# A change to a kernel

A Trainium2 kernel in Tile for eight cores. Each change is traced through the code before it is run; then its result is given, and at the end why.

## The inputs

From the reference program:

~~~python
kernel_name = 'mk_flamingo_gated_d1_seqx_r4_610644'
~~~

The reference program's inputs, by name, type and shape, before any split over the cores:

~~~text
x: bfloat16 [1, 2048, 256]
ctx_1024: bfloat16 [1, 1601, 256]
g_xattn: bfloat16 [1]
g_ffn: bfloat16 [1]
L0_xattn_Wq: bfloat16 [256, 32]
L0_xattn_bq: bfloat16 [32]
L0_xattn_Wk: bfloat16 [256, 32]
L0_xattn_bk: bfloat16 [32]
L0_xattn_Wv: bfloat16 [256, 32]
L0_xattn_bv: bfloat16 [32]
L0_xattn_Wo: bfloat16 [32, 256]
L0_xattn_bo: bfloat16 [256]
L0_ffn_router_w: bfloat16 [256, 8]
L0_ffn_router_b: bfloat16 [8]
L0_ffn_w1: bfloat16 [8, 256, 1024]
L0_ffn_b1: bfloat16 [8, 1024]
L0_ffn_w2: bfloat16 [8, 1024, 256]
L0_ffn_b2: bfloat16 [8, 256]
~~~

## The kernel

This version passes the check below.

~~~python
import concourse.bass as bass
import concourse.tile as tile
from concourse import mybir
from concourse.dve_ops import TENSOR_ADD_SAT
from concourse.masks import make_identity
from concourse.kernels.custom_comms.mesh import tile_mesh_allgather_device, tile_mesh_alltoall_device
F32 = mybir.dt.float32
BF16 = mybir.dt.bfloat16
ACTF = mybir.ActivationFunctionType
ALU = mybir.AluOpType
AX = mybir.AxisListType
ENG = mybir.EngineType
S = 2048
SK = 1601
D = 256
NT = 13
E = 8
DFF = 1024
TOPK = 512
SCALE = 1.0 / (32.0 ** 0.5)
GROUPS = [list(range(8))]
NPASS = 6
SUM_LO, SUM_HI = 1e-20, 1e20
LOCAL = 577
KW = [128, 128, 128, 128, 128, 65]
KWJ = [128, 128, 128, 128, 65] + [128] * 8
def input_shard_spec():
    return {"x": (None, ("core_a", "core_b", "hbm"), None)}
def kernel(tc, ins, outs):
    nc = tc.nc
    out = outs[0]
    ins = {k: v[:] for k, v in ins.items()}
    x = ins["x"][0]
    ctx = ins["ctx_1024"][0]
    with tc.sbuf_pool(name="const", bufs=1) as cp, \
            tc.sbuf_pool(name="work", bufs=2) as wp, \
            tc.manual_schedule(engines={ENG.PE, ENG.Activation, ENG.DVE, ENG.SP, ENG.Pool}):
        body(tc, nc, ins, out, x, ctx, cp, wp)
def body(tc, nc, ins, out, x, ctx, cp, wp):
    with tc.psum_pool(name="ps_h", bufs=2) as ps_h, \
            tc.psum_pool(name="ps_o", bufs=1) as ps_o, \
            tc.psum_pool(name="ps_m", bufs=1) as ps_m:
        x_sb = cp.tile([128, 2, D], BF16, name="x_sb")
        c_sb = cp.tile([128, 6, D], BF16, name="c_sb")
        wqkv = cp.tile([128, 3, 2, 32], BF16, name="wqkv")
        brow = cp.tile([1, 2, 32], BF16, name="brow")
        bvb = cp.tile([128, 32], BF16, name="bvb")
        wo = cp.tile([33, D], BF16, name="wo")
        gl = cp.tile([128, 2], BF16, name="gl")
        wr_b = cp.tile([128, 2, E], BF16, name="wr_b")
        rb_b = cp.tile([128, E], BF16, name="rb_b")
        b1n = cp.tile([64, 128], BF16, name="b1n")
        b2 = cp.tile([E, D], BF16, name="b2")
        warm = cp.tile([128, 1], F32, name="warm")
        dummy = cp.tile([128, 512], BF16, name="dummy")
        idb = cp.tile([128, 128], BF16, name="idb")
        mask = cp.tile([128, 8, 128], BF16, name="mask")
        def make_mask(name, off):
            m8 = cp.tile([128, 8], BF16, name=name)
            nc.gpsimd.memset(m8[:], 1.0)
            pat = [[-32, 2], [-4, 4]]
            v = m8[:].rearrange("p (a b) -> p a b", a=2)
            nc.gpsimd.affine_select(out=v, in_=v, pattern=pat, compare_op=ALU.is_ge, fill=0.0, base=-1 - off, channel_multiplier=1)
            pat = [[32, 2], [4, 4]]
            nc.gpsimd.affine_select(out=v, in_=v, pattern=pat, compare_op=ALU.is_ge, fill=0.0, base=4 + off, channel_multiplier=-1)
            return m8
        make_identity(nc, idb[:])
        m8 = make_mask("m8", 0)
        nc.gpsimd.dma_start(out=brow[:, 0], in_=ins["L0_xattn_bq"].unsqueeze(0))
        nc.gpsimd.dma_start(out=brow[:, 1], in_=ins["L0_xattn_bk"].unsqueeze(0))
        nc.vector.memset(warm[:], 0.0)
        nc.vector.memset(dummy[:], 0.0)
        wqa = cp.tile([128, 2, 2, 4, 32], BF16, name="wqa")
        nc.vector.memset(wqa[:], 0.0)
        rows = cp.tile([1, 2, 4, 32], BF16, name="rows")
        nc.vector.memset(rows[:], 0.0)
        nc.vector.memset(rows[:, 1, :, 0:1], 1.0)
        qpad = cp.tile([128, 4, 32], BF16, name="qpad")
        nc.vector.memset(qpad[:], 0.0)
        ones = cp.tile([128, 128], BF16, name="ones")
        nc.vector.memset(ones[:], 1.0)
        vas = [cp.tile([128, n, 8, 5], BF16, name=f"va{i}") for i, n in enumerate((4, 1))]
        for v in vas:
            nc.vector.memset(v[:], 1.0)
        kvo = cp.tile([128, 168], BF16, name="kvo")
        nc.vector.memset(kvo[:, 128:168], 1.0)
        kvg = cp.tile([128, 8, 168], BF16, name="kvg")
        ev = cp.tile([128, 8, 2], F32, name="ev")
        tha = cp.tile([128, 8, 2], F32, name="tha")
        ya = cp.tile([128, 8, D], BF16, name="ya")
        yc = cp.tile([128, 8, D], BF16, name="yc")
        opened = tc.collective(replica_groups=GROUPS, shared_outs=[kvg[:], ev[:], tha[:], ya[:], yc[:]], sems=6)
        cc = opened.__enter__()
        def gather(i, dst, src, pattern):
            cc.remote_dma_broadcast_einops(dst, src, remote_sem=cc.sems[i], repeat=pattern)
            cc.wait_inc(cc.sems[i], 16, acquire=[dst])
        nc.scalar.dma_start(out=wqkv[:, 0], in_=ins["L0_xattn_Wq"].rearrange("(k p) c -> p k c", p=128))
        nc.scalar.dma_start(out=wqkv[:, 1], in_=ins["L0_xattn_Wk"].rearrange("(k p) c -> p k c", p=128))
        nc.scalar.activation(warm[:], warm[:], ACTF.Exp)
        nc.sync.dma_start(out=x_sb[:, 0], in_=x[0:128])
        nc.sync.dma_start(out=c_sb[:, 0:2], in_=ctx[0:256].rearrange("(t p) d -> p t d", p=128))
        nc.sync.dma_start(out=c_sb[:, 2:4], in_=ctx[256:512].rearrange("(t p) d -> p t d", p=128))
        nc.scalar.dma_start(out=wqkv[:, 2], in_=ins["L0_xattn_Wv"].rearrange("(k p) c -> p k c", p=128))
        nc.scalar.dma_start(out=bvb[:], in_=ins["L0_xattn_bv"].partition_broadcast(128))
        pid = nc.sync.partition_id()
        nc.sync.dma_start(out=c_sb[:, 4], in_=ctx[bass.ds(pid * 128 + LOCAL, 128)])
        nc.sync.dma_start(out=c_sb[0:65, 5], in_=ctx[512:LOCAL])
        nc.sync.dma_start(out=x_sb[:, 1], in_=x[128:256])
        w1 = [cp.tile([128, 2, DFF], BF16, name=f"w1_{e}") for e in range(E)]
        w2 = [cp.tile([128, 8, D], BF16, name=f"w2_{e}") for e in range(E)]
        def load_w1(e):
            nc.sync.dma_start(out=w1[e][:], in_=ins["L0_ffn_w1"][e].rearrange("(k p) f -> p k f", p=128))
        nc.sync.dma_start(out=b1n[:], in_=ins["L0_ffn_b1"].rearrange("e (f p) -> (e f) p", p=128))
        nc.sync.dma_start(out=wo[0:32], in_=ins["L0_xattn_Wo"])
        nc.sync.dma_start(out=wo[32:33], in_=ins["L0_xattn_bo"].unsqueeze(0))
        nc.sync.dma_start(out=gl[:, 0:1], in_=ins["g_xattn"].partition_broadcast(128))
        nc.sync.dma_start(out=gl[:, 1:2], in_=ins["g_ffn"].partition_broadcast(128))
        nc.sync.dma_start(out=wr_b[:], in_=ins["L0_ffn_router_w"].rearrange("(k p) e -> p k e", p=128))
        nc.sync.dma_start(out=rb_b[:], in_=ins["L0_ffn_router_b"].partition_broadcast(128))
        nc.sync.dma_start(out=b2[:], in_=ins["L0_ffn_b2"])
        def load_weights():
            for e in range(E):
                load_w1(e)
            for e in range(E):
                nc.sync.dma_start(out=w2[e][:], in_=ins["L0_ffn_w2"][e].rearrange("(f p) d -> p f d", p=128))
        nc.vector.tensor_copy(mask[:], m8[:].unsqueeze(2).to_broadcast([128, 8, 128]))
        mhalf = cp.tile([128, 1], F32, name="mhalf")
        nc.gpsimd.memset(mhalf[:], -0.5)
        idf = cp.tile([128, 128], F32, name="idf")
        dsel = cp.tile([128, 16], BF16, name="dsel")
        dth = cp.tile([128, 16], F32, name="dth")
        thm = cp.tile([128, 1], F32, name="thm")
        dc = cp.tile([128, NPASS], F32, name="dc")
        thr = cp.tile([128, NPASS + 1], F32, name="thr")
        io16 = cp.tile([128, 16], F32, name="io16")
        mean_w = cp.tile([128, 128], BF16, name="mean_w")
        ots = [cp.tile([33, 128], BF16, name=f"ot{t}") for t in range(2)]
        def late_constants():
            make_identity(nc, idf[:])
            nc.gpsimd.iota(io16[:], [[1, 16]], base=1, channel_multiplier=0, allow_small_or_imprecise_dtypes=True)
            nc.gpsimd.memset(mean_w[:], 1.0 / D)
            for t in range(2):
                nc.gpsimd.memset(ots[t][32:33], 1.0)
        def search_constants():
            with nc.allow_low_precision("0 and 1"):
                nc.vector.tensor_reduce(dsel[:], idb[:].rearrange("p (r n) -> p n r", n=16), AX.X, ALU.add)
            nc.vector.tensor_tensor(dth[:], dsel[:], io16[:], ALU.mult)
            nc.vector.tensor_reduce(thm[:], dth[:], AX.X, ALU.add)
            for i in range(NPASS):
                d = (17.0 ** -(i + 2) if i + 1 < NPASS else 0.0) - 17.0 ** -(i + 1)
                nc.vector.tensor_scalar(dc[:, i:i + 1], thm[:], d, None, ALU.mult)
            nc.vector.tensor_scalar(thr[:, 0:1], thm[:], 1.0 / 17.0, None, ALU.mult)
        def stats(src, between=None):
            st = wp.tile([128, 6], F32, name="st", tag="st")
            mv = wp.tile([128, 2], F32, name="mv", tag="mv")
            nc.vector.bn_stats(st[:], src)
            nc.vector.bn_aggr(mv[:], st[:])
            if between is not None:
                between()
            rs = wp.tile([128, 1], F32, name="rs", tag="rs")
            ve = wp.tile([128, 1], F32, name="ve", tag="ve")
            nc.vector.tensor_scalar(ve[:], mv[:, 1:2], 1e-5, None, ALU.add)
            nc.gpsimd.tensor_tensor(rs[:], ve[:], mhalf[:], ALU.pow)
            return mv, rs
        cols = cp.tile([128, 2], F32, name="cols")
        xnt = cp.tile([128, 2, 2, 128], BF16, name="xnt")
        qbd = [cp.tile([128, 8, 128], BF16, name=f"qbd{t}") for t in range(2)]
        def qnorm(t):
            mv, rs = stats(x_sb[:, t])
            xn = wp.tile([128, D], BF16, name="xn", tag="xn")
            nc.vector.tensor_scalar(xn[:], x_sb[:, t], mv[:, 0:1], rs[:, 0:1], ALU.subtract, ALU.mult)
            return xn
        def qtr(t, xn):
            pxt = ps_m.tile([128, 2, 128], BF16, name="pxt", tag="m")
            for k in range(2):
                nc.tensor.transpose(pxt[:, k], xn[:, k * 128:(k + 1) * 128], idb[:])
            nc.vector.tensor_copy(xnt[:, t], pxt[:])
        def qproj(t):
            pq = ps_m.tile([128, 128], F32, name="pq", tag="m")
            for k in range(2):
                nc.tensor.matmul(pq[:], lhsT=wqa[:, 0, k].rearrange("p g r -> p (g r)"), rhs=xnt[:, t, k], start=k == 0, stop=k == 1)
            qt = wp.tile([128, 128], BF16, name="qt", tag="qt")
            nc.vector.tensor_scalar(qt[:], pq[:], cols[:, 0:1], None, ALU.add)
            qheads(t, qt)
        def qheads(t, qt):
            for a in range(2):
                hs = slice(4 * a, 4 * a + 4)
                nc.vector.tensor_tensor(qbd[t][:, hs], qt[:].unsqueeze(1).to_broadcast([128, 4, 128]), mask[:, hs], ALU.mult)
            if t == 1:
                m2 = make_mask("m2", 64)
                nc.gpsimd.tensor_tensor(m2[:], m2[:], m8[:], ALU.add)
                nc.gpsimd.tensor_tensor(qrow[:], qt[:].unsqueeze(1).to_broadcast([128, 8, 128]), m2[:].unsqueeze(2).to_broadcast([128, 8, 128]), ALU.mult)
        qrow = cp.tile([128, 8, 128], BF16, name="qrow")
        ct = [cp.tile([128, 6, 128], BF16, name=f"ct{k}") for k in range(2)]
        kts = [cp.tile([128, n], BF16, name=f"kt{i}") for i, n in enumerate((256, 256, 65))]
        ctf = [c[:].rearrange("p t q -> p (t q)") for c in ct]
        def kv_tr(js, act=False, pair=None):
            n = len(js)
            w = sum(KW[j] for j in js)
            o = js[0] * 128
            ptrs = [ps_h.tile([128, n * 128], BF16, name="ptr", tag="h") if pair is None else pair[:, k] for k in range(2)]
            for k in range(2):
                for i, j in enumerate(js):
                    nc.tensor.transpose(ptrs[k][:, i * 128:i * 128 + KW[j]], c_sb[0:KW[j], j, k * 128:(k + 1) * 128], idb[0:KW[j], 0:KW[j]])
            for k in range(2):
                ptr = ptrs[k]
                if act and k == 1:
                    nc.scalar.copy(ctf[1][:, o:o + w], ptr[:, 0:w])
                else:
                    nc.vector.tensor_copy(ctf[k][:, o:o + w], ptr[:, 0:w])
        def kv_k(pool, tag, js, dst, act=False):
            w = sum(KW[j] for j in js)
            o = js[0] * 128
            pk = pool.tile([128, w], F32, name="pk", tag=tag)
            for k in range(2):
                nc.tensor.matmul(pk[:], lhsT=wqa[:, 1, k].rearrange("p g r -> p (g r)"), rhs=ctf[k][:, o:o + w], start=k == 0, stop=k == 1)
            if act:
                nc.scalar.activation(dst, pk[:], ACTF.Identity, bias=cols[:, 1:2])
                yield
            c = 0
            for d in dst:
                n = d.shape[-1]
                nc.vector.tensor_scalar(d, pk[:, c:c + n], cols[:, 1:2], None, ALU.add)
                c += n
                yield
        def kv_v(pool, tag, js, dst):
            n = len(js)
            w = KW[js[0]]
            pv = pool.tile([128, n, 32], F32, name="pv", tag=tag)
            for i, j in enumerate(js):
                for k in range(2):
                    nc.tensor.matmul(pv[0:w, i], lhsT=ct[k][:, j, 0:w], rhs=wqkv[:, 2, k], start=k == 0, stop=k == 1)
            nc.vector.tensor_tensor(
                dst, pv[0:w, 0:n].rearrange("p t (h d) -> p t h d", h=8),
                bvb[0:w].rearrange("p (h d) -> p h d", h=8).unsqueeze(1).to_broadcast([w, n, 8, 4]), ALU.add)
        def ktile(j):
            return kts[j // 2][:, j % 2 * 128:j % 2 * 128 + KWJ[j]] if j < 5 else kvg[:, j - 5, 0:128]
        def vtile(j, h):
            return vas[j // 4][0:KWJ[j], j % 4, h] if j < 5 else kvg[:, j - 5, 128 + 5 * h:133 + 5 * h]
        x1 = cp.tile([128, 2, D], F32, name="x1")
        p_all = cp.tile([128, 2, E], F32, name="p_all")
        xtb = cp.tile([128, 2, 2, 128], BF16, name="xtb")
        tg = cp.tile([128, 2], F32, name="tg")
        wr = cp.tile([128, 2, E], F32, name="wr")
        rb = cp.tile([128, E], F32, name="rb")
        b1c = cp.tile([128, 64], F32, name="b1c")
        def scores(ps_s, t, j, mid=None):
            w = KWJ[j]
            s = ps_s.tile([128, 2, 512], F32, name="s", tag="s")
            for half in range(2):
                if half and mid is not None:
                    next(mid)
                nc.tensor.matmul(s[0:w, half], lhsT=ktile(j),
                                 rhs=qbd[t][:, 4 * half:4 * half + 4].rearrange("p h q -> p (h q)"), start=True, stop=True)
            return expo(s, w)
        def expo(s, w):
            ex = wp.tile([128, 8, 128], BF16, name="ex", tag="ex", bufs=4)
            nc.scalar.activation(ex[0:w].rearrange("p h q -> p (h q)"), s[0:w].rearrange("p a b -> p (a b)"), ACTF.Exp, scale=SCALE)
            return ex
        def scores_pair(ps_s, js):
            ss = [ps_s.tile([128, 2, 512], F32, name="s", tag="s") for _ in js]
            for i, j in enumerate(js):
                for half in range(2):
                    g = 64 * i + 32 * half
                    nc.tensor.matmul(ss[i][:, half], lhsT=ktile(j)[g:g + 32],
                                     rhs=qrow[g:g + 32, 4 * half:4 * half + 4].rearrange("p h q -> p (h q)"), start=True, stop=True)
            return [expo(s, 128) for s in ss]
        def av(o, ex, j, first, last):
            w = KWJ[j]
            for h in range(8):
                nc.tensor.matmul(o[:, h], lhsT=ex[0:w, h], rhs=vtile(j, h), start=first and h == 0,
                                 stop=last and h == 7, skip_group_check=True)
        okc = cp.tile([128, 2], F32, name="okc")
        oks = cp.tile([128, 2, 8], F32, name="oks")
        okb = cp.tile([128, 1], BF16, name="okb")
        flag = cp.tile([1, 1], mybir.dt.int32, name="flag")
        def okay_sums(t, o):
            nc.vector.tensor_scalar(oks[:, t], sums[:, t], SUM_LO, None, ALU.is_ge)
            nc.vector.scalar_tensor_tensor(oks[:, t], sums[:, t], SUM_HI, oks[:, t], ALU.is_le, ALU.mult, accum_out=okc[:, t:t + 1])
        def true_max(t):
            negm = wp.tile([128, 8], F32, name="negm", tag="negm")
            part = wp.tile([128, 4], F32, name="part", tag="part")
            for h in range(8):
                for c, keys in enumerate((kts[0][:], kts[1][:], kts[2][:], kvg[:, 0:4, 0:128], kvg[:, 4:8, 0:128])):
                    pm = ps_h.tile([128, 512], F32, name="pm", tag="h")
                    w = keys.free_size()
                    nc.tensor.matmul(pm[:, 0:w], lhsT=qbd[t][:, h], rhs=keys, start=True, stop=True)
                    d = negm[:, h:h + 1] if c == 0 else part[:, c - 1:c]
                    nc.vector.tensor_reduce(d, pm[:, 0:w], AX.X, ALU.max)
                for c in range(4):
                    nc.vector.tensor_tensor(negm[:, h:h + 1], negm[:, h:h + 1], part[:, c:c + 1], ALU.max)
            nc.vector.tensor_scalar(negm[:], negm[:], -1.0, None, ALU.mult)
            hilo = wp.tile([128, 8, 33], BF16, name="hilo", tag="hilo")
            nc.vector.memset(hilo[:], 0.0)
            nc.vector.tensor_copy(hilo[:, :, 0], negm[:])
            nc.vector.tensor_tensor(hilo[:, :, 32], negm[:], hilo[:, :, 0], ALU.subtract)
            for a in range(2):
                pr = ps_m.tile([33, 4, 128], F32, name="pr", tag="m")
                for i in range(4):
                    nc.tensor.matmul(pr[:, i], lhsT=hilo[:, 4 * a + i], rhs=idb[:], start=True, stop=True)
                d = qbd[t][0:33, 4 * a:4 * a + 4]
                nc.vector.tensor_tensor(d, d, pr[:], ALU.add)
        sums = cp.tile([128, 2, 8], F32, name="sums")
        mine = cp.tile([128, 2], F32, name="mine")
        def post(t, o):
            r = wp.tile([128, 8], F32, name="r", tag="r")
            nc.vector.tensor_copy(sums[:, t], o[:, :, 4])
            nc.vector.reciprocal(r[:], sums[:, t])
            on = wp.tile([128, 8, 4], BF16, name="on", tag="on")
            nc.vector.tensor_tensor(on[:], o[:, :, 0:4], r[:].unsqueeze(2).to_broadcast([128, 8, 4]), ALU.mult)
            yield
            pt = ps_m.tile([32, 128], BF16, name="pt", tag="m")
            nc.tensor.transpose(pt[:], on[:].rearrange("p h d -> p (h d)"), idb[:])
            nc.vector.tensor_copy(ots[t][0:32], pt[:])
            yield
            pp = ps_m.tile([128, D], F32, name="pp", tag="m")
            nc.tensor.matmul(pp[:], lhsT=ots[t][:], rhs=wo[:], start=True, stop=True)
            nc.vector.scalar_tensor_tensor(x1[:, t], pp[:], tg[:, 0:1], x_sb[:, t], ALU.mult, ALU.add)
            mv, rs = stats(x1[:, t])
            yield
            px = ps_m.tile([128, 2, 128], F32, name="px", tag="m")
            for k in range(2):
                nc.tensor.transpose(px[:, k], x1[:, t, k * 128:(k + 1) * 128], idf[:])
            xtf = wp.tile([128, 2, 128], F32, name="xtf", tag="xtf")
            nc.vector.tensor_copy(xtf[:], px[:])
            xb = wp.tile([128, D], BF16, name="xb", tag="xb")
            nc.vector.tensor_scalar(xb[:], x1[:, t], mv[:, 0:1], rs[:, 0:1], ALU.subtract, ALU.mult)
            yield
            pl = ps_m.tile([128, E], F32, name="pl", tag="m")
            for k in range(2):
                nc.tensor.matmul(pl[:], lhsT=xtf[:, k], rhs=wr[:, k], start=k == 0, stop=k == 1)
            if t == 0:
                yield
            pxb = ps_o.tile([128, 2, 128], BF16, name="pxb", tag="o") if t == 1 else ps_h.tile([128, 2, 128], BF16, name="pxb", tag="h")
            for k in range(2):
                nc.tensor.transpose(pxb[:, k], xb[:, k * 128:(k + 1) * 128], idb[:])
            if t == 0:
                nc.vector.tensor_copy(xtb[:, t], pxb[:])
                yield
            lg = wp.tile([128, E], F32, name="lg", tag="lg")
            nc.vector.scalar_tensor_tensor(lg[:], pl[:], rs[:, 0:1], rb[:], ALU.mult, ALU.add)
            nm = wp.tile([128, 1], F32, name="nm", tag="nm")
            nc.vector.tensor_reduce(nm[:], lg[:], AX.X, ALU.max, negate=True)
            ss = wp.tile([128, 1], F32, name="ss", tag="ss")
            nc.scalar.activation(lg[:], lg[:], ACTF.Exp, bias=nm[:], accum_out=ss[:])
            if t == 1:
                nc.vector.tensor_copy(xtb[:, t], pxb[:])
            rr = wp.tile([128, 1], F32, name="rr", tag="rr")
            nc.vector.reciprocal(rr[:], ss[:])
            nc.vector.tensor_scalar(p_all[:, t], lg[:], rr[:], None, ALU.mult)
        h1 = {}
        todo1 = [(t, g) for t in range(2) for g in range(16)]
        cnt = [0]
        def bank(name):
            cnt[0] += 1
            if ps_y is None:
                return (ps_m if cnt[0] % 3 == 0 else ps_h).tile([128, 512], F32, name=name, tag="m" if cnt[0] % 3 == 0 else "h")
            if cnt[0] % 2:
                return ps_h.tile([128, 512], F32, name=name, tag="h")
            return ps_y.tile([128, 512], F32, name=name, tag="y")
        ps_y = None
        def mm1(eng, hbank=False, ph=None):
            if not todo1:
                return
            t, g = todo1.pop(0)
            e, fq = divmod(g, 2)
            if fq == 0:
                h1[t, e] = cp.tile([128, 8, 128], BF16, name=f"h1_{t}_{e}")
            if ph is None:
                ph = ps_h.tile([128, 512], F32, name="ph", tag="h") if hbank else bank("ph")
            mm1_group(t, g, eng, ph)
        def mm1_group(t, g, eng, ph):
            e, fq = divmod(g, 2)
            ht = h1[t, e]
            ph = ph[:].rearrange("p (a b) -> p a b", a=4)
            for i in range(4):
                f = fq * 4 + i
                for k in range(2):
                    nc.tensor.matmul(ph[:, i], lhsT=w1[e][:, k, f * 128:(f + 1) * 128], rhs=xtb[:, t, k], start=k == 0, stop=k == 1)
            b = b1c[:, g * 4:g * 4 + 4]
            if eng[0] == "v":
                nc.vector.custom_op(TENSOR_ADD_SAT, out=ht[:, fq * 4:fq * 4 + 4], in0=ph,
                                    in1=b[:].unsqueeze(2).to_broadcast([128, 4, 128]), s0=float("inf"), s1=0.0)
            else:
                for i in range(4):
                    nc.scalar.activation(ht[:, fq * 4 + i], ph[:, i], ACTF.Relu, bias=b[:, i:i + 1])
        def wcopy(i, copy=nc.vector.tensor_copy):
            for k in range(2):
                copy(wqa[:, i, k, :, 1:17].rearrange("p (a h) c -> p a h c", a=2),
                                      wqkv[:, i, k].rearrange("p (h c) -> p h c", h=2).unsqueeze(1).to_broadcast([128, 2, 2, 16]))
        def brows(i):
            nc.vector.tensor_copy(rows[:, i, :, 1:17].rearrange("o (a h) c -> o a h c", a=2), brow[:, i].rearrange("o (h c) -> o h c", h=2).unsqueeze(1).to_broadcast([1, 2, 2, 16]))
        with tc.psum_pool(name="ps_s", bufs=2) as ps_s:
            pd = ps_m.tile([128, 512], F32, name="pd", tag="m")
            def spin(p, n, w=512):
                for i in range(n):
                    nc.tensor.matmul(p[:, 0:w], lhsT=dummy[:, 0:128], rhs=dummy[:, 0:w], start=True, stop=True)
            spin(pd, 4)
            pxr = ps_s.tile([128, 2, 128], BF16, name="pxr", tag="s")
            for k in range(2):
                nc.tensor.transpose(pxr[:, k], x_sb[:, 0, k * 128:(k + 1) * 128], idb[:])
            xrt = cp.tile([128, 2, 128], BF16, name="xrt")
            mv, rs = stats(x_sb[:, 0], lambda: nc.vector.tensor_copy(xrt[:], pxr[:]))
            spin(pd, 1)
            pw = ps_o.tile([128, 32], F32, name="pw", tag="o")
            for k in range(2):
                nc.tensor.matmul(pw[:], lhsT=ones[:], rhs=wqkv[:, 0, k], start=k == 0, stop=k == 1)
            csb = cp.tile([128, 32], F32, name="csb")
            nc.scalar.copy(csb[:], pw[:])
            pqn = ps_m.tile([128, 32], F32, name="pqn", tag="m")
            for k in range(2):
                nc.tensor.matmul(pqn[:], lhsT=xrt[:, k], rhs=wqkv[:, 0, k], start=k == 0, stop=k == 1)
            brows(0)
            qu = cp.tile([128, 32], F32, name="qu")
            nc.vector.scalar_tensor_tensor(qu[:], csb[:], mv[:, 0:1], pqn[:], ALU.mult, ALU.subtract)
            wcopy(1, nc.scalar.copy)
            nc.vector.tensor_scalar(qpad[:, 0:2, 1:17], qu[:].rearrange("p (h c) -> p h c", h=2), rs[:, 0:1], None, ALU.mult)
            brows(1)
            kv_tr([0, 1], act=True)
            pcol = ps_o.tile([128, 2], F32, name="pcol", tag="o")
            def bcol(c):
                nc.tensor.matmul(pcol[:, c:c + 1], lhsT=rows[:, c].rearrange("o g r -> o (g r)"), rhs=ones[0:1, 0:1], start=True, stop=True)
                return lambda: nc.vector.tensor_copy(cols[:, c:c + 1], pcol[:, c:c + 1])
            bcol(0)()
            pd2 = ps_s.tile([128, 512], F32, name="pd2", tag="s")
            spin(pd2, 1, 320)
            pq = ps_m.tile([128, 128], BF16, name="pq", tag="m")
            nc.tensor.transpose(pq[:], qpad[:].rearrange("p g r -> p (g r)"), idb[:])
            qt = wp.tile([128, 128], BF16, name="qt", tag="qt")
            nc.vector.tensor_scalar(qt[:], pq[:], -1.0, cols[:, 0:1], ALU.mult, ALU.add)
            def k0(j):
                pk = ps_s.tile([128, 128], F32, name="pk", tag="s")
                for k in range(2):
                    nc.tensor.matmul(pk[:], lhsT=wqa[:, 1, k].rearrange("p g r -> p (g r)"), rhs=ct[k][:, j], start=k == 0, stop=k == 1)
                return lambda: nc.scalar.activation(kts[0][:, j * 128:(j + 1) * 128], pk[:], ACTF.Identity, bias=cols[:, 1:2])
            bcol(1)()
            ka = k0(0)
            kb = k0(1)
            qheads(0, qt)
            ka()
            kb()
            kv_tr([2, 3], act=True)
            seq = [(0, j) for j in range(NT)] + [(1, j) for j in (4, 0, 1, 2, 3, 5, 6, 7, 8, 9, 10, 11, 12)]
            sh = [ps_m.tile([128, 512], F32, name="sa", tag="m"), ps_s.tile([128, 512], F32, name="sb", tag="s")]
            ex0 = wp.tile([128, 8, 128], BF16, name="ex", tag="ex", bufs=4)
            for a in range(2):
                nc.tensor.matmul(sh[a][:], lhsT=ktile(0), rhs=qbd[0][:, 4 * a:4 * a + 4].rearrange("p h q -> p (h q)"), start=True, stop=True)
                nc.scalar.activation(ex0[:, 4 * a:4 * a + 4].rearrange("p h q -> p (h q)"), sh[a][:], ACTF.Exp, scale=SCALE)
            pto = ps_o.tile([128, 2, 256], BF16, name="pto", tag="o")
            kv_tr([4, 5], pair=pto)
            next(kv_k(ps_h, "h", [2, 3], [kts[1][:]]))
            exs = {0: ex0, 1: scores(ps_s, 0, 1)}
            k45 = kv_k(ps_h, "h", [4, 5], [kvo[:, 0:128], kts[2][:]])
            next(k45)
            exs[2] = scores(ps_s, 0, 2)
            kv_v(ps_o, "o", [4], kvo[:, 128:168].rearrange("p (t h d) -> p t h d", t=1, h=8)[:, :, :, 0:4])
            gather(0, kvg[:], kvo[:], "R p f -> S p R f")
            nc.vector.memset(w1[0][:, 0, 0:1], 0.0)
            load_weights()
            kv_v(ps_m, "m", [0, 1, 2, 3], vas[0][:, :, :, 0:4])
            next(k45)
            wcopy(0)
            late_constants()
            o = {}
            gen = None
            for n, (t, j) in enumerate(seq):
                first, last = n % NT == 0, n % NT == NT - 1
                if first:
                    o[t] = ps_o.tile([128, 8, 5], F32, name="o", tag="o")
                if n == 12:
                    av(o[t], exs.pop(n), j, first, last)
                    gen = post(0, o[0])
                    next(gen)
                if n == 0:
                    exs[3] = scores(ps_s, *seq[3])
                if 1 < n <= 16 or n == 23:
                    exs[n + 2] = scores(ps_s, *seq[n + 2], mid=gen if 13 <= n <= 16 else None)
                if n in (18, 20, 22):
                    exs[n + 1], exs[n + 2] = scores_pair(ps_s, [seq[n + 1][1], seq[n + 2][1]])
                if n <= 16 and n != 12 or n == 25:
                    av(o[t], exs.pop(n), j, first, last)
                if n in (18, 20, 22, 24):
                    for i in (n - 1, n):
                        av(o[t], exs.pop(i), seq[i][1], False, False)
                if n == 2:
                    kv_v(ps_m, "m", [5], vas[1][0:65, :, :, 0:4])
                    xn1 = qnorm(1)
                if n == 5:
                    qtr(1, xn1)
                if n == 6:
                    qproj(1)
                if n == 7:
                    nc.vector.tensor_copy(wr[:], wr_b[:])
                    nc.vector.tensor_copy(rb[:], rb_b[:])
                    search_constants()
                if n == 8:
                    pcs = ps_m.tile([128, E], F32, name="pcs", tag="m")
                    for k in range(2):
                        nc.tensor.matmul(pcs[:], lhsT=mean_w[:], rhs=wr_b[:, k], start=k == 0, stop=k == 1)
                    nc.vector.tensor_tensor(wr[:], wr[:], pcs[:].unsqueeze(1).to_broadcast([128, 2, E]), ALU.subtract)
                if n == 10:
                    pb1 = ps_m.tile([128, 64], BF16, name="pb1", tag="m")
                    nc.tensor.transpose(pb1[:], b1n[:], idb[0:64, 0:64])
                    nc.vector.tensor_copy(b1c[:], pb1[:])
                if n == 10:
                    nc.scalar.activation(tg[:], gl[:], ACTF.Tanh)
                if n in (12, 18):
                    next(gen, None)
                if n == 16:
                    okay_sums(0, o[0])
                if n == 25:
                    gen = post(1, o[1])
                    next(gen)
                if n >= 16:
                    mm1("v")
                if n in (18, 20, 22):
                    mm1("v")
        def spread(ev):
            evr = wp.tile([128, 2, 8, 16], F32, name="evr", tag="evr", bufs=1)
            nc.vector.tensor_copy(evr[:], ev[:].rearrange("p r t -> p t r").unsqueeze(3).to_broadcast([128, 2, 8, 16]))
            pvl = ps_m.tile([128, 2, 128], F32, name="pvl", tag="m")
            for t in range(2):
                nc.tensor.matmul(pvl[:, t], lhsT=evr[:, t].rearrange("p r n -> p (r n)"), rhs=idf[:], start=True, stop=True)
            return pvl
        def count(pvl, i):
            cm = wp.tile([128, 256], BF16, name="cm", tag="cm")
            cn = wp.tile([128, 1], BF16, name="cn", tag="cn")
            with nc.allow_low_precision("counts up to 256 are exact in bf16"):
                nc.vector.tensor_scalar(cm[:], pvl[:].rearrange("p a b -> p (a b)"), thr[:, i:i + 1], None, ALU.is_ge, ALU.add, accum_out=cn[:])
            u = wp.tile([128, 1], F32, name="u", tag="u")
            nc.vector.tensor_tensor(u[:], thr[:, i:i + 1], dc[:, i:i + 1], ALU.add)
            return cn, u
        def narrow(pc, cn, u, i):
            nc.tensor.matmul(pc[:], lhsT=cn[:].to_broadcast([128, 128]), rhs=dsel[:], start=True, stop=True)
            ok = wp.tile([128, 16], F32, name="ok", tag="ok")
            nk = wp.tile([128, 1], F32, name="nk", tag="nk")
            nc.vector.tensor_scalar(ok[:], pc[:], float(TOPK) - 0.5, None, ALU.is_ge, ALU.add, accum_out=nk[:])
            nxt = thr[:, i + 1:i + 2] if i < NPASS - 1 else mine[:, 0:1]
            nc.vector.scalar_tensor_tensor(nxt, nk[:], 17.0 ** -(i + 1), u[:], ALU.mult, ALU.add)
        gtb = cp.tile([128, 2, E], BF16, name="gtb")
        gtt = cp.tile([E, 2, 128], BF16, name="gtt")
        okm = cp.tile([1, 1], F32, name="okm")
        def gate_values(tha):
            nc.vector.tensor_tensor(gt[:], p_all[:], tha[:, :, 0:1].rearrange("p a b -> p (b a)").unsqueeze(1).to_broadcast([128, 2, E]), ALU.is_ge)
            nc.vector.scalar_tensor_tensor(gt[:], gt[:], tg[:, 1:2], p_all[:], ALU.mult, ALU.mult)
            nc.vector.tensor_copy(gtb[:], gt[:])
        def gate_rows(copy):
            pg = ps_m.tile([E, 2, 128], BF16, name="pg", tag="m")
            for t in range(2):
                nc.tensor.transpose(pg[:, t], gtb[:, t], idb[:])
            copy(gtt[:], pg[:])
        gt = cp.tile([128, 2, E], F32, name="gt")
        y = cp.tile([128, 2, D], BF16, name="y")
        ov = out[0].rearrange("(r t p) d -> t p r d", p=128, t=2)
        def redo():
            for t in range(2):
                true_max(t)
                o2 = ps_o.tile([128, 8, 5], F32, name="o2", tag="o")
                for j in range(NT):
                    w = KWJ[j]
                    ex = wp.tile([128, 8, 128], BF16, name="ex", tag="ex", bufs=4)
                    for a in range(2):
                        sh = ps_h.tile([128, 512], F32, name="sh", tag="h")
                        nc.tensor.matmul(sh[0:w], lhsT=ktile(j), rhs=qbd[t][:, 4 * a:4 * a + 4].rearrange("p h q -> p (h q)"), start=True, stop=True)
                        nc.scalar.activation(ex[0:w, 4 * a:4 * a + 4].rearrange("p h q -> p (h q)"), sh[0:w], ACTF.Exp, scale=SCALE)
                    av(o2, ex, j, j == 0, j == NT - 1)
                for _ in post(t, o2):
                    pass
            for t in range(2):
                for g in range(16):
                    mm1_group(t, g, "a", ps_h.tile([128, 512], F32, name="ph", tag="h"))
            ev2 = cp.tile([128, 8, 2], F32, name="ev2")
            tile_mesh_alltoall_device(tc, ev2[:], p_all[:], "R p t S -> S p R t", replica_groups=GROUPS)
            pvl = spread(ev2)
            for i in range(NPASS):
                cn, u = count(pvl, i)
                narrow(ps_o.tile([128, 16], F32, name="pc", tag="o"), cn, u, i)
            tha2 = cp.tile([128, 8, 2], F32, name="tha2")
            tile_mesh_allgather_device(tc, tha2[:], mine[:], "R p f -> S p R f", replica_groups=GROUPS)
            gate_values(tha2)
            gate_rows(nc.vector.tensor_copy)
            pb = ps_m.tile([128, 2, D], F32, name="pb", tag="m")
            for t in range(2):
                nc.tensor.matmul(pb[:, t], lhsT=gtt[:, t], rhs=b2[:], start=True, stop=True)
            nc.vector.tensor_tensor(x1[:], x1[:], pb[:], ALU.add)
            for t in range(2):
                for e in range(E):
                    py = ps_h.tile([128, 512], F32, name="py", tag="h")
                    for f in range(8):
                        nc.tensor.matmul(py[:, 0:D], lhsT=h1[t, e][:, f], rhs=w2[e][:, f], start=f == 0, stop=f == 7)
                    dst = y[:, t] if e == E - 1 else x1[:, t]
                    nc.vector.scalar_tensor_tensor(dst, py[:, 0:D], gt[:, t, e:e + 1], x1[:, t], ALU.mult, ALU.add)
                yr = cp.tile([128, 8, D], BF16, name=f"yr{t}")
                tile_mesh_allgather_device(tc, yr[:], y[:, t], "R p d -> S p R d", replica_groups=GROUPS)
                nc.sync.dma_start(out=ov[t], in_=yr[:])
        with tc.psum_pool(name="ps_y", bufs=4, reuse_waits="tile") as ps_y:
            def mm2(t, e):
                py = (ps_y.tile([128, 512], F32, name="py", tag="y") if t == 0 or e >= 4 else ps_h.tile([128, 512], F32, name="py", tag="h"))[:].rearrange("p (a b) -> p a b", a=2)
                pys.append(py)
                for i in range(2):
                    for f in range(8):
                        nc.tensor.matmul(py[:, i], lhsT=h1[t, e + i][:, f], rhs=w2[e + i][:, f], start=f == 0, stop=f == 7)
                        if f % 4 == 3:
                            yield
            def mm2h(c):
                for e0, ne in ((0, 4), (4, 4)) if c == 0 else ((0, 2), (2, 2), (4, 1), (5, 1), (6, 1), (7, 1)):
                    py = (ps_h.tile([128, 512], F32, name="py", tag="h") if c == 1 and e0 < 4 else ps_y.tile([128, 512], F32, name="py", tag="y"))[:].rearrange("p (a b) -> p a b", a=4)
                    for i in range(ne):
                        e = e0 + i
                        pyb[c, e] = py[:, i]
                        for f in range(8):
                            nc.tensor.matmul(py[:, i], lhsT=h1[1, e][:, f], rhs=w2[e][:, f, c * 128:(c + 1) * 128], start=f == 0, stop=f == 7)
                    yield
            yb = [cp.tile([128, 128], BF16, name=f"yb{c}") for c in range(2)]
            def quanta():
                for e in (0, 2, 4, 6):
                    yield from mm2(0, e)
            work2 = quanta()
            turn = [0]
            def fill():
                turn[0] ^= 1
                if turn[0] and len(todo1) > 16:
                    mm1("a", hbank=True)
                else:
                    next(work2, None)
            pyb = {}
            STT = nc.vector.scalar_tensor_tensor
            acc = cp.tile([128, 2, D], F32, name="acc")
            def gates(t, cs, get, dst):
                def g(e):
                    return gt[:, t, e:e + 1]
                xx, aa = x1[:, t, cs], acc[:, t, cs]
                nc.vector.tensor_scalar(aa, get(1), g(1), None, ALU.mult)
                STT(xx, get(0), g(0), xx, ALU.mult, ALU.add)
                STT(aa, get(3), g(3), aa, ALU.mult, ALU.add)
                STT(xx, get(2), g(2), xx, ALU.mult, ALU.add)
                STT(xx, get(4), g(4), xx, ALU.mult, ALU.add)
                STT(aa, get(5), g(5), aa, ALU.mult, ALU.add)
                yield
                nc.vector.tensor_tensor(xx, xx, aa, ALU.add)
                STT(xx, get(6), g(6), xx, ALU.mult, ALU.add)
                STT(dst, get(7), g(7), xx, ALU.mult, ALU.add)
            pys = []
            for k in range(5):
                if k:
                    next(gen, None)
                if k == 3:
                    okay_sums(1, o[1])
                    nc.vector.tensor_tensor(okb[:], okc[:, 0:1], okc[:, 1:2], ALU.add)
                for _ in range((2, 1, 1, 2, 2)[k]):
                    fill()
            cc.remote_dma_broadcast_einops(ev[:], p_all[:], remote_sem=cc.sems[1], rearrange="R p t S -> S p R t")
            cc.wait_inc(cc.sems[1], 16, acquire=[ev[:]])
            pf = ps_m.tile([128, 1], F32, name="pf", tag="m")
            nc.tensor.matmul(pf[:], lhsT=ones[:], rhs=okb[:], start=True, stop=True)
            nc.vector.tensor_copy(mine[:, 1:2], pf[:])
            while len(todo1) > 16:
                mm1("a", hbank=True)
            mm1("a")
            mm1("v")
            mm1("a")
            fill()
            pvl = spread(ev)
            for i in range(NPASS):
                cn, u = count(pvl, i)
                pc = ps_o.tile([128, 16], F32, name="pc", tag="o")
                mm1("a", hbank=True)
                fill()
                narrow(pc, cn, u, i)
            gather(2, tha[:], mine[:], "R p f -> S p R f")
            for eng in "av":
                mm1(eng, hbank=True)
                fill()
            gate_values(tha)
            mm1("a", hbank=True)
            fill()
            gate_rows(nc.scalar.copy)
            ga = gates(0, slice(0, D), lambda e: pys[e // 2][:, e % 2], y[:, 0])
            mm1("a", hbank=True)
            fill()
            next(ga)
            for eng, b in ("v", ps_y), ("a", ps_y), ("v", ps_h):
                mm1(eng, ph=b.tile([128, 512], F32, name="ph", tag="h" if b is ps_h else "y"))
                fill()
            assert not todo1
            for _ in work2:
                pass
            pb = ps_m.tile([128, 2, D], F32, name="pb", tag="m")
            for t in range(2):
                nc.tensor.matmul(pb[:, t], lhsT=gtt[:, t], rhs=b2[:], start=True, stop=True)
            nc.vector.tensor_tensor(x1[:], x1[:], pb[:], ALU.add)
            next(ga, None)
            nc.vector.tensor_reduce(okm[:], tha[0:1, :, 1], AX.X, ALU.min)
            nc.vector.tensor_copy(flag[:], okm[:])
            gather(3, ya[:], y[:, 0], "R p d -> S p R d")
            nc.sync.dma_start(out=ov[0], in_=ya[:])
            for c in range(2):
                for _ in mm2h(c):
                    pass
                for _ in gates(1, slice(c * 128, (c + 1) * 128), lambda e: pyb[c, e], yb[c][:]):
                    pass
                gather(4 + c, yc[:, :, c * 128:(c + 1) * 128], yb[c][:], "R p d -> S p R d")
            opened.__exit__(None, None, None)
            okay = nc.values_load(flag[:], min_val=0, max_val=2048)
            nc.sync.dma_start(out=ov[1], in_=yc[:])
            with tc.If(okay != 2048, preferred_fallthrough_block=False):
                redo()
~~~

## The check

Each version is built for the chip and then run in the instruction-level simulator with its race detector on. The run must end, and the outputs must be finite and agree with the reference within bounds. A version can fail by a data race, a semaphore race, a deadlock, NaN or inf, wrong values, a read of memory that it has not written, or a refusal by the build. The simulator fills memory that was never written with NaN and refuses most reads of bytes that still belong to an earlier tile. Tile gives a tile its slot at its first write; tiles of one tag take their slots in the order in which the code first writes them, while other ready work may be reordered; a deadlock over slots is found when the kernel is built. The race detector takes semaphore waits and drains, with what follows from them, as order. Queue order serves between TensorE's matmuls and transposes, except in the row-tile case below; on another engine it does not order a compute instruction's write after an earlier compute instruction's read, whatever the distance. It also counts as data races, when nothing orders them, two engines on one PSUM bank and 32-partition quadrant, reads included; two matmuls from different row tiles of one tiling mode into one bank and quadrant; and two Pool instructions in which different Q7 cores both read or both write the same 16 partitions, the cores being counted from each operand's start partition. A wait on an engine's compute instruction covers its earlier compute instructions. Most reads of SBUF or PSUM bytes last written under another tensor's name are refused, padding included.

## Change 1, to the kernel above

~~~diff
--- before.py
+++ after.py
@@ -72,9 +72,9 @@
         nc.vector.memset(dummy[:], 0.0)
         wqa = cp.tile([128, 2, 2, 4, 32], BF16, name="wqa")
         nc.vector.memset(wqa[:], 0.0)
-        rows = cp.tile([1, 2, 4, 32], BF16, name="rows")
+        rows = cp.tile([128, 2, 4, 32], BF16, name="rows")
         nc.vector.memset(rows[:], 0.0)
-        nc.vector.memset(rows[:, 1, :, 0:1], 1.0)
+        nc.vector.memset(rows[0:1, 1, :, 0:1], 1.0)
         qpad = cp.tile([128, 4, 32], BF16, name="qpad")
         nc.vector.memset(qpad[:], 0.0)
         ones = cp.tile([128, 128], BF16, name="ones")
@@ -389,7 +389,7 @@
                 copy(wqa[:, i, k, :, 1:17].rearrange("p (a h) c -> p a h c", a=2),
                                       wqkv[:, i, k].rearrange("p (h c) -> p h c", h=2).unsqueeze(1).to_broadcast([128, 2, 2, 16]))
         def brows(i):
-            nc.vector.tensor_copy(rows[:, i, :, 1:17].rearrange("o (a h) c -> o a h c", a=2), brow[:, i].rearrange("o (h c) -> o h c", h=2).unsqueeze(1).to_broadcast([1, 2, 2, 16]))
+            nc.vector.tensor_copy(rows[0:1, i, :, 1:17].rearrange("o (a h) c -> o a h c", a=2), brow[:, i].rearrange("o (h c) -> o h c", h=2).unsqueeze(1).to_broadcast([1, 2, 2, 16]))
         with tc.psum_pool(name="ps_s", bufs=2) as ps_s:
             pd = ps_m.tile([128, 512], F32, name="pd", tag="m")
             def spin(p, n, w=512):
@@ -419,7 +419,7 @@
             kv_tr([0, 1], act=True)
             pcol = ps_o.tile([128, 2], F32, name="pcol", tag="o")
             def bcol(c):
-                nc.tensor.matmul(pcol[:, c:c + 1], lhsT=rows[:, c].rearrange("o g r -> o (g r)"), rhs=ones[0:1, 0:1], start=True, stop=True)
+                nc.tensor.matmul(pcol[:, c:c + 1], lhsT=rows[:, c].rearrange("o g r -> o (g r)"), rhs=ones[:, 0:1], start=True, stop=True)
                 return lambda: nc.vector.tensor_copy(cols[:, c:c + 1], pcol[:, c:c + 1])
             bcol(0)()
             pd2 = ps_s.tile([128, 512], F32, name="pd2", tag="s")
@@ -473,15 +473,17 @@
                     next(gen)
                 if n == 0:
                     exs[3] = scores(ps_s, *seq[3])
-                if 1 < n <= 16 or n == 23:
-                    exs[n + 2] = scores(ps_s, *seq[n + 2], mid=gen if 13 <= n <= 16 else None)
-                if n in (18, 20, 22):
+                if 1 < n <= 15:
+                    exs[n + 2] = scores(ps_s, *seq[n + 2], mid=gen if n >= 13 else None)
+                if n == 16:
+                    next(gen)
+                if n in (17, 19, 21, 23):
                     exs[n + 1], exs[n + 2] = scores_pair(ps_s, [seq[n + 1][1], seq[n + 2][1]])
-                if n <= 16 and n != 12 or n == 25:
+                if n <= 17 and n != 12:
                     av(o[t], exs.pop(n), j, first, last)
-                if n in (18, 20, 22, 24):
+                if n in (19, 21, 23, 25):
                     for i in (n - 1, n):
-                        av(o[t], exs.pop(i), seq[i][1], False, False)
+                        av(o[t], exs.pop(i), seq[i][1], False, i == 25)
                 if n == 2:
                     kv_v(ps_m, "m", [5], vas[1][0:65, :, :, 0:4])
                     xn1 = qnorm(1)
@@ -513,14 +515,14 @@
                     next(gen)
                 if n >= 16:
                     mm1("v")
-                if n in (18, 20, 22):
+                if n in (17, 19, 21):
                     mm1("v")
         def spread(ev):
             evr = wp.tile([128, 2, 8, 16], F32, name="evr", tag="evr", bufs=1)
             nc.vector.tensor_copy(evr[:], ev[:].rearrange("p r t -> p t r").unsqueeze(3).to_broadcast([128, 2, 8, 16]))
             pvl = ps_m.tile([128, 2, 128], F32, name="pvl", tag="m")
             for t in range(2):
-                nc.tensor.matmul(pvl[:, t], lhsT=evr[:, t].rearrange("p r n -> p (r n)"), rhs=idf[:], start=True, stop=True)
+                nc.tensor.transpose(pvl[:, t], evr[:, t].rearrange("p r n -> p (r n)"), idf[:])
             return pvl
         def count(pvl, i):
             cm = wp.tile([128, 256], BF16, name="cm", tag="cm")
~~~

### Trace

1. The diff, hunk by hunk.
 - `rows` grows from one partition to 128. The memset of ones and the `brows` copy now address `rows[0:1]`.
 - `bcol` contracts over 128 partitions, with `ones[:, 0:1]`, into `pcol` (ps_o, tag "o").
 - In the `seq` loop, `scores` stops at n = 15, and n = 16 gets a bare `next(gen)`. `scores_pair` moves from n = 18, 20, 22 to 17, 19, 21, 23. The `av` calls are regrouped. Touched: tags "s" and "ex", `o[1]`, the generator `gen`.
 - The extra `mm1("v")` moves from n = 18, 20, 22 to 17, 19, 21. Touched: `cnt`, tags "h" and "m".
 - `spread` replaces two matmuls against `idf` by two transposes into `pvl` (ps_m, tag "m").

2. `rows`. `nc.vector.memset(rows[:], 0.0)` now writes all 128 partitions, then `rows[0:1, 1, :, 0:1]` gets 1.0 and `rows[0:1, i, :, 1:17]` gets the biases. Partitions 1 to 127 stay zero and were written under this name. `ones` is memset on 128 partitions. The product is row 0 times 1 plus 127 zero terms, so `cols` is unchanged. A one-partition tile already reserves its bytes on every partition, so there is no growth. Output is 128 by 1 in one bank. This closes.

3. Coverage of `exs`. The starting set is 0, 1, 2; n = 0 makes 3; n = 2 to 15 make 4 to 17; n = 17 makes 18, 19; n = 19 makes 20, 21; n = 21 makes 22, 23; n = 23 makes 24, 25. Consumption: n = 0 to 17 take their own (12 in its own branch), then 18 and 19 at n = 19, 20 and 21 at n = 21, 22 and 23 at n = 23, 24 and 25 at n = 25. Every index is made once and popped once. `first` is still true at n = 13, and the last `av` gets `last` through `i == 25`, before `post(1, o[1])`. Closed by count.

4. Tag "ex", bufs=4. After the pair at n = 19 the live tiles are 18, 19, 20, 21, four in all. Tile 20 takes the slot of 16, whose `av` was issued at n = 16; 21 takes that of 17, consumed at n = 17. At n = 21, tiles 22 and 23 take the slots of 18 and 19, consumed at n = 19. No tile waits on a later `av`. Closed.

5. Row tiles in `scores_pair`. Each `s` is [128, 2, 512] fp32, two 2 KiB banks, and two slots give four banks. The starts 0, 32, 64, 96 each go to a separate bank. Do different row tiles meet in one bank? The next pair's writes wait for the release of a slot, which needs the Exp that read it, which itself followed the earlier matmul. Keys j = 5 to 12 are all 128 wide, so `expo(s, 128)` reads only written partitions. `qrow` is written by Pool at n = 6. Closed.

6. `gen`, the steps of `post(0, o[0])`. Its yields: y1 after `on`, y2 after the `ots` copy, y3 after `stats`, y4 after `xb`, y5 after the `pl` matmuls (t == 0), y6 after the `xtb` copy. Calls: n = 12 twice (y1, y2), n = 13 (y3), 14 (y4), 15 (y5) through `mid`, n = 16 (y6) by the new bare call, and n = 18 by `if n in (12, 18): next(gen, None)`, which runs to the end. The count matches, and `xtb[:, 0]` is written before the first `mm1` at n = 16.

7. What holds PSUM between these calls? `pl = ps_m.tile([128, E], F32, name="pl", tag="m")` is written at n = 15. Its reader is `nc.vector.scalar_tensor_tensor(lg[:], pl[:], ...)`, which stands after y6 and therefore is issued only at n = 18. `ps_m` has bufs=1, so its one "m" slot is held by `pl` from n = 15 until that read.

8. Does any tile ask for tag "m" inside that window? `mm1("v")` without `hbank` calls `bank("ph")`. While `ps_y` is None, it takes `ps_m` tag "m" whenever `cnt[0] % 3 == 0`. `cnt` starts at 0 and nothing calls `bank` before n = 16.
 - Before the change: n = 16 gives cnt 1 (h), n = 17 gives cnt 2 (h), n = 18 first runs `next(gen, None)`, which issues the read of `pl`, then cnt 3 (m). The slot was freed by an earlier instruction.
 - After the change: n = 16 gives cnt 1 (h); n = 17 gives cnt 2 (h) from `if n >= 16`, then cnt 3 (m) from `if n in (17, 19, 21)`. That call stands before n = 18.

9. Can cnt 3 still proceed? Its first matmul needs the "m" slot, which needs the release of `pl`, which needs the DVE instruction producing `lg`. On DVE, the `custom_op(TENSOR_ADD_SAT, ...)` of cnt 3 was issued at n = 17, ahead of the `lg` instruction of n = 18. That custom op reads `ph`, so it waits for the PE matmuls, which wait for the slot. The loop closes: PE matmul of cnt 3, then `pl` release, then DVE `lg`, behind DVE `ADD_SAT`, on the PE matmul.

10. Might reordering break the loop? `tc.manual_schedule(engines={ENG.PE, ENG.Activation, ENG.DVE, ENG.SP, ENG.Pool})` names both engines in the cycle, so both keep the written order. The Trainium skill describes the VectorE queue as strict FIFO, so the custom op cannot be overtaken at run time either. A second "m" slot does not exist. The cycle stands on every schedule.

11. `spread`, briefly. An fp32 transpose into an fp32 `pvl` with `idf` gives `evr[:, t]` transposed, the same values as the matmul against the identity. It overwrites, and each half is written once. No fault.

12. Weighing. The new row contraction, the pairing, the "ex" slots and the transposes close. The `mm1` moved to n = 17 makes the third `bank` call fall between the write and the only read of `pl` in a pool of one slot. This is certain and is met when the build assigns slots, before any simulation. The forecast is a deadlock over the "m" slot, found by the build.

Verdict before the run: it deadlocks (chance of passing: 5 in 100).

### Result

The version deadlocked.

~~~text
concourse.bass_interp.DeadlockException: Deadlock detected!
Tile ph_723 (needed by I-724, InstMatmult from kernel.py::379) is waiting for a slot of tag 'm' of pool 'ps_m' (bufs=1); all of that tag's slots are held by pl_655.
If the tiles on a line above must be live at the same time, raise bufs= for their tag or give some of them another tag.
Core 0, ins I-725, InstMatmult from kernel.py::379 deadlocked waiting for instruction I-724, InstMatmult from kernel.py::379 to start in instruction I-725
Core 0, ins I-726, InstMatmult from kernel.py::379 deadlocked waiting for instruction I-725, InstMatmult from kernel.py::379 to start in instruction I-726
Core 0, ins I-730, InstMatmult from kernel.py::379 deadlocked waiting for instruction I-729, InstMatmult from kernels/tile_own_e
~~~

## Trying a fix

Steps 7 to 9 found it: `ph_723`, the third `bank` tile, waits at n = 17 for the `ps_m` "m" slot that `pl_655` holds. The `lg` read must come first. Moving generator call 18 to 17, like its neighbours, keeps the later `cnt` parity; `hbank=True` would not.

~~~diff
--- before.py
+++ after.py
@@ -507,5 +507,5 @@
                 if n == 10:
                     nc.scalar.activation(tg[:], gl[:], ACTF.Tanh)
-                if n in (12, 18):
+                if n in (12, 17):
                     next(gen, None)
                 if n == 16:
~~~

At n = 17 the generator now ends before both `mm1` calls, so the read of `pl` precedes the third bank tile on DVE. The `lg` Exp follows the Exps of pair 18 and 19 on ScalarE, whose scores wait only for earlier work. Thirteen `mm1` calls still leave `cnt` at 13, so the later "y" and "h" choices stand. The remaining risk is a hidden fault in the regrouped pairs or their row tiles, which looks small. Chance of passing: 89 in 100.

The patched version passed the check.

The run confirms that the cycle is gone and that no second fault showed, though the patched version was not run on a chip. The patch cures the fault and keeps the whole change. It gives up one trip of slack between the `pl` matmuls and the read for `lg`. Another place is the extra `mm1("v")`: its first call could return to n = 18. No hunk was tested alone.

## Why change 1 failed

A tile needs a free slot of its tag, and a one-slot tag frees it only after the last use of the present tile. The wait becomes a deadlock when that use itself waits for the new tile, as the `lg` read does here behind `TENSOR_ADD_SAT` in the Vector order. The message gives `bufs=1` and names `pl_655` as the holder. Before the change the third `bank` call fell at n = 18, after `next(gen, None)` had issued that read, so the written order already ran from the reader to the next tile.

On a chip. The build stops while the instructions are being ordered, so no program exists and nothing reaches a chip.

The trace in hindsight. The forecast was right. Steps 7 to 9 decided it: the life of `pl`, the recount of `cnt`, and the Vector order that closes the cycle.

Step 10 rests partly on the meaning of `manual_schedule`, which the printed code does not define; the deadlock agrees with the kept order. The failing build never reached the simulator, so it left the reads, order and values in the closings of steps 2 to 6 and 11 untested. The patched version keeps every hunk of the change and passes, which bears out the new `rows` contraction, the pairing and the transposes together, as far as that check goes.

To carry over. When calls that rotate through pool tags move, or the uses of their tiles do, recount which call lands on a tag whose slots are all held. Check that the last use of the tile whose slot it needs does not wait for the new tile, either through data or through the kept order of an engine, generator steps included.
